# A change to a kernel

A Trainium2 kernel in raw Bass. Each change is traced through the code before it is run; then its result is given, and at the end why.

## The inputs

From the reference program:

~~~python
kernel_name = 'mk_gnn_preln_d2_gnn_r8_e4f5ab'
~~~

The reference program's inputs, by name, type and shape:

~~~text
x: float32 [6250, 96]
src: int32 [106250]
dst: int32 [106250]
L0_gnn_qW: float32 [96, 96]
L0_gnn_kW: float32 [96, 96]
L0_gnn_vW: float32 [96, 96]
L1_gnn_W_gcn: float32 [96, 96]
L1_gnn_b_gcn: float32 [96]
L1_gnn_W_lin: float32 [96, 96]
L1_gnn_b_lin: float32 [96]
~~~

## The kernel

This version passes the check below. Parts that the changes do not touch are left out, as marked.

~~~python
from contextlib import ExitStack
import concourse.bass as bass
from concourse import mybir
ALU = mybir.AluOpType
ACT = mybir.ActivationFunctionType
AX = mybir.AxisListType
F32 = mybir.dt.float32
BF16 = mybir.dt.bfloat16
I32 = mybir.dt.int32
U8 = mybir.dt.uint8
P = 128
HEADS = 4
EPS = 1e-5
CLIP = 10.0
GRP = 4
# ... lines 16 to 22 stand in the diff
    def __call__(self, ins):
        ins.then_inc(self.sem, 1)
        self.n += 1
    def wait(self, but=0):
        if self.n > but:
            self.eng.wait_ge(self.sem, self.n - but)
    def link(self, ins):
        self(ins)
        self.wait()
def gnn_kernel(nc, x, src, dst, qW, kW, vW, W_gcn, b_gcn, W_lin, b_lin, out):
    N, D = x.shape
    E = src.shape[0]
    DH = D // HEADS
    MSG = D + HEADS
    NB = -(-N // P)
    NS = NB + 1
    FULL = N // P
    REST = N - FULL * P
    NCOL = -(-E // (P * TPI)) * TPI
    LAST = E - (P - 1) * NCOL
    PAD_KEY = NB * P
    NT = -(-((E + NB * (P - 1)) // P) // TPI) * TPI
    NTP = NT + TPI
    GROUPS = NT // P + 1
    TAIL = NT - (GROUPS - 1) * P
    HT = NTP // 2
    ITERS = NT // TPI
    LANE = 1024
    HALF = LANE // 2
# ... lines 52 to 61 stand in the diff
    assert NS == 5 * PER and PER == 2 * UNIT
    BACK = P * NCOL // LANE
    ctx = ExitStack()
    with ctx:
        def sb(name, shape, dt=F32):
            return ctx.enter_context(nc.sbuf_tensor(name, shape, dt))
        def ps(name):
            return ctx.enter_context(nc.psum_tensor(name, [P, 512], F32))
        def sem(name):
# ... lines 71 to 76 stand in the diff
        Q = sb("Q", [P, NS, D])
        T1 = sb("T1", [P, NS, D])
        sums = sb("sums", [P, NS, MSG])
        G = sb("G", [P, NS, D])
        gf = G[:, :, :].rearrange("p b d -> p (b d)")
        back_pair = gf[:, 0:2 * LANE].bitcast(I32).rearrange("p (c k) -> p c k", k=2)
        nxt_i = gf[:, 2 * LANE:2 * LANE + NCOL].bitcast(I32)
        sign_out = gf[:, 2 * LANE + NCOL:2 * LANE + 2 * NCOL].bitcast(BF16).rearrange("p (k c) -> p k c", k=2)
        src_i = sb("src_i", [P, NCOL], I32)
        dst_i = sb("dst_i", [P, NCOL], I32)
        bkt_b = sb("bkt_b", [P, NT], BF16)
        low_b = sb("low_b", [P, NT], BF16)
        pair1 = sb("pair1", [P, NCOL, 2], I32)
# ... lines 90 to 98 stand in the diff
        over = sb("over", [P, 2, NB])
        rows = sb("rows", [P, GROUPS, 2 * P], I32)
        rows_f = sb("rows_f", [P, 2 * P])
# ... lines 102 to 113 stand in the diff
        iota_n = sb("iota_n", [P, P])
        iota_b = sb("iota_b", [P, P], BF16)
        diff = sb("diff", [P, P])
        ident = sb("ident", [P, P])
        ident_b = sb("ident_b", [P, P], BF16)
        ones = sb("ones", [P, P])
        zero_b = sb("zero_b", [P, P], BF16)
# ... lines 121 to 137 stand in the diff
        var = sb("var", [P, NS])
        rstd = sb("rstd", [P, NS])
# ... lines 140 to 159 left out
        psA = [ps("psA0"), ps("psA1")]
        psB = [ps("psB0"), ps("psB1")]
        turned_hot = [psA[n][:, 0:GRP * P // 2].bitcast(BF16) for n in range(2)]
# ... lines 163 to 168 stand in the diff
        s_pads = sem("pads_set")
# ... lines 170 to 175 stand in the diff
        s_begun = sem("begun_made")
        s_tile = sem("tile_data_on_pe")
        s_tiled = sem("tile_data_kept")
        s_vf = sem("vector_chain_unsorted")
        s_stat = sem("inverse_roots0")
# ... lines 181 to 189 left out
        s_lane = [[sem(f"lane_done{k}{h}") for h in range(2)] for k in range(2)]
        s_plain = [[sem(f"signs_off{k}{h}") for h in range(2)] for k in range(2)]
        s_turn = [[sem(f"sort_turned{k}{h}") for h in range(2)] for k in range(2)]
# ... lines 193 to 200 stand in the diff
        s_root = [sem("root0"), sem("root1")]
# ... lines 202 to 213 left out
        s_rows = sem("rows_loaded")
# ... lines 215 to 217 left out
        s_edge0 = sem("edges0_unpacked")
# ... lines 219 to 231 left out
        s_msg = sem("messages_made")
# ... lines 233 to 241 left out
        def wide(t, b0, b1):
            return t[:, b0:b1].rearrange("p (b a) -> p b a", a=1).to_broadcast([P, b1 - b0, D])
        block = ctx.enter_context(nc.Block())
        @block.sync
        def _(sp):
# ... lines 247 to 256 left out
            def store_table(k, table):
                blocks = table.rearrange("(b p) w -> p b w", p=P)
                with sp.Fori(0, NS // PER) as i:
                    for u in range(2):
                        sp.wait_ge(s_pkv[k], i * PER + (u + 1) * UNIT)
                        at = i * PER + u * UNIT
                        sp.dma_start(blocks[:, bass.ds(at, UNIT), :],
# ... lines 264 to 269 stand in the diff
                full = min(b1, FULL)
                sp.dma_start(out[b0 * P:full * P, :].rearrange("(b p) d -> p b d", p=P), T1[:, b0:full, :]).then_inc(s_out, 16)
            sp.dma_start(out[FULL * P:N, :], T1[0:REST, FULL, :]).then_inc(s_out, 16)
            sp.wait_ge(s_out, 16 * (len(CHUNKS) + 1))
        @block.gpsimd
        def _(pool):
            nc.gpsimd.iota(iota_t, [[1, NTP]], base=0, channel_multiplier=0,
                           allow_small_or_imprecise_dtypes=True).then_inc(s_iota, 1)
            nc.gpsimd.iota(iota_n[:], [[1, P]], base=0, channel_multiplier=0,
                           allow_small_or_imprecise_dtypes=True).then_inc(s_iota, 1)
            nc.gpsimd.iota(diff[:], [[1, P]], base=0, channel_multiplier=-1,
# ... lines 281 to 296 stand in the diff
                        pool.wait_ge(s_idx[k], i * GPI + (g + 1))
                        if not first:
                            pool.wait_ge(free, i * GPI + (g + 1 - GPI))
                        pool.sem_inc(s_pool, 1)
                        for j in range(GRP):
                            n = g * GRP + j
                            nc.gpsimd.indirect_dma_start(
                                out=got[:, n, 0:width], out_offset=None, in_=table,
                                in_offset=bass.IndirectOffsetOnAxis(ap=idx_ring[:, n:n + 1], axis=0)).then_inc(s_got[k][g], 16)
                one(0, True)
                if after_first:
                    after_first()
                with pool.Fori(1, ITERS) as i:
                    one(i, False)
            def stage_tiles(k):
                def one(i, first):
                    for u in range(2):
# ... lines 314 to 316 left out
                        if not first:
                            pool.wait_ge(s_pT[k], i * PER + ((u + 1) * UNIT - PER))
                            pool.sem_inc(s_pool, 1)
                        nc.gpsimd.tensor_copy(stage[:, u, :, :].rearrange("p b d -> p (b d)"),
                                              H[:, bass.ds(i * PER + u * UNIT, UNIT), :].rearrange("p b d -> p (b d)")
                                              ).then_inc(s_pstage[k], 1)
# ... lines 323 to 328 stand in the diff
            nc.gpsimd.tensor_scalar(H[:, :, :], H[:, :, :], 0.0, None, ALU.max).then_inc(s_act[0], 1)
# ... lines 330 to 338 stand in the diff
            gathers(1, g_table, D, s_part[1])
            for n, (b0, b1) in enumerate(CHUNKS):
                pool.wait_ge(s_mish, n + 1)
                nc.gpsimd.tensor_tensor(T1[:, b0:b1, :], T1[:, b0:b1, :], X[:, b0:b1, :], ALU.add).then_inc(s_fin, 1)
        @block.scalar
        def _(act):
# ... lines 345 to 352 left out
            def root_of(k, n):
                cut = bass.ds(n * PER, PER) if k else slice(0, NS)
                act.wait_ge(s_var[k], n + 1)
                nc.scalar.activation(rstd[:, cut], var[:, cut], ACT.Sqrt).then_inc(s_root[k], 1)
# ... lines 357 to 363 stand in the diff
                    for h in range(2):
                        cut = slice(h * HALF, (h + 1) * HALF)
                        act.wait_ge(s_lane[k][h], s + 1)
                        nc.scalar.activation(plain[:, cut], keys[0][:, cut], ACT.Copy,
                                             scale=signs[:, s:s + 1]).then_inc(s_plain[k][h], 1)
                    for h in range(2):
                        cut = slice(h * HALF, (h + 1) * HALF)
                        act.wait_ge(s_back[k][h], s + 1)
# ... lines 372 to 378 stand in the diff
                        act.wait_ge(s_pmm[k], b - 1)
                    nc.scalar.copy(hT[:, j % 2, :], psA[j % 2][0:D, 0:P]).then_inc(s_phT[k], 1)
                def products(b, j, i, first):
                    bank = psB[j % 2]
                    act.wait_ge(s_pmm[k], b + 1)
                    nc.scalar.copy(Q[:, bass.ds(b, 1), :].rearrange("p a d -> p (a d)"),
                                   bank[:, D:2 * D] if k else bank[:, 0:D]).then_inc(s_pq[k], 1)
                    if k == 0:
                        if j % UNIT == 0 and not first:
                            act.wait_ge(s_tab[k][j // UNIT], i * 16)
                        nc.scalar.copy(kv_stage[:, j, :], bank[:, D:3 * D]).then_inc(s_pkv[k], 1)
                    else:
                        nc.scalar.activation(G[:, bass.ds(b, 1), :].rearrange("p a d -> p (a d)"), bank[:, 0:D], ACT.Copy,
                                             scale=dinv[:, bass.ds(b, 1)]).then_inc(s_pkv[k], 1)
                def chunk(i, first=False, last=False):
                    keep_turned(i * PER, 0, first)
                    for j in range(PER):
                        if j + 1 < PER:
                            keep_turned(i * PER + (j + 1), j + 1, first)
# ... lines 398 to 415 stand in the diff
                sort_turns(0, lambda s: None)
                act.wait_ge(s_pair, 2)
                act.dma_start(list1[0:BACK * LANE, :].rearrange("(p c) k -> p (c k)", p=BACK),
                              back_pair[0:BACK, :, :].rearrange("p c k -> p (c k)")).then_inc(s_list1, 16)
            with act.Else():
# ... lines 421 to 435 stand in the diff
                for g in range(GPI):
# ... lines 437 to 462 left out
            with act.Fori(1, ITERS) as i:
                attention(i, False)
            act.wait_ge(s_degr, 1)
            nc.scalar.activation(root[:], deg[:], ACT.Sqrt).then_inc(s_degroot, 1)
# ... lines 467 to 473 stand in the diff
            with act.Fori(0, ITERS) as i:
# ... lines 475 to 477 left out
            for n, (b0, b1) in enumerate(CHUNKS):
                act.wait_ge(s_y, n + 1)
                nc.scalar.activation(H[:, b0:b1, :], G[:, b0:b1, :], ACT.Exp).then_inc(s_ye, 1)
# ... lines 481 to 490 stand in the diff
                        for n in range(TURNS):
                            c = h * HALF + n * P
                            mm = nc.tensor.transpose(psA[h][:, n:P * TURNS:TURNS], plain[:, c:c + P], ident[:])
                        mm.then_inc(s_turn[k][h], 1)
                    for h in range(2):
                        pe.wait_ge(s_cross[k][h], s + 1)
                        for n in range(TURNS):
# ... lines 498 to 513 stand in the diff
                    if not (first and j < 2):
                        pe.wait_ge(s_phT[k], b - 1)
                    nc.tensor.transpose(psA[j % 2][0:D, 0:P], stage[:, j // UNIT, j % UNIT, :], ident[:]).then_inc(s_pT[k], 1)
                def chunk(i, first):
                    turn(i * PER, 0, i, first)
                    for j in range(PER):
                        b = i * PER + j
                        if j + 1 < PER:
                            turn(b + 1, j + 1, i, first)
                        pe.wait_ge(s_phT[k], b + 1)
                        if not (first and j < 2):
# ... lines 525 to 554 stand in the diff
                    mm = nc.tensor.transpose(turned_hot[g % 2][:, j * P:(j + 1) * P], hot_b[:, g, j, :], ident_b[:])
                mm.then_inc(s_hotp, 1)
# ... lines 557 to 567 left out
            def attention(i, first):
                buckets = load_buckets(i * TPI + (LEAD + GRP), TPI)
                for g in range(GPI):
# ... lines 571 to 589 left out
                    mm.then_inc(s_part[0], 1)
            pe.wait_ge(s_tiled, 1)
# ... lines 592 to 594 left out
            queries(0, load_buckets(LEAD, GRP), 0)
# ... lines 596 to 602 stand in the diff
                if g >= 2:
                    pe.wait_ge(s_rowk, g - 1)
                nc.tensor.transpose(psA[g % 2][:, 0:T], rows_f[0:T, 0:2 * P:2], ident[0:T, 0:T])
                nc.tensor.transpose(psA[g % 2][:, P:P + T], rows_f[0:T, 1:2 * P:2],
                                    ident[0:T, 0:T]).then_inc(s_rowT, 1)
# ... lines 608 to 623 left out
        def _(dve):
# ... lines 625 to 627 left out
            nc.vector.memset(X[:, FULL:NS, :], 0.0)
            nc.vector.memset(ones[:], 1.0)
# ... lines 630 to 659 stand in the diff
                    if after:
# ... lines 661 to 682 left out
                for lev in range(1, IN_LANE):
                    start = max(ready)
                    ready = [start, start]
                    for e in reversed(range(lev)):
# ... lines 687 to 692 stand in the diff
                ready = [c.n, c.n]
                for s in range(ACROSS + 1):
# ... lines 695 to 720 left out
                    for e, h in steps:
                        src_b = (start_at + (IN_LANE - 2 - e)) % 2
                        cut = slice(h * HALF, (h + 1) * HALF)
                        assert e > 0 or src_b == 1
# ... lines 725 to 756 stand in the diff
                v.link(nc.vector.tensor_scalar(mean[:, cut], mean[:, cut], 1.0 / D, None, ALU.mult))
                return nc.vector.tensor_tensor(H[:, cut, :], X[:, cut, :], wide(mean, b0, b1), ALU.subtract)
            def variance(k, b0, b1):
                cut = slice(b0, b1)
                v.link(nc.vector.tensor_reduce(var[:, cut], T1[:, cut, :], AX.X, ALU.add))
                nc.vector.tensor_scalar(var[:, cut], var[:, cut], 1.0 / D, EPS, ALU.mult, ALU.add).then_inc(s_var[k], 1)
            def inverse_root(k, b0, b1, n=0):
                dve.wait_ge(s_root[k], n + 1)
                return nc.vector.reciprocal(rstd[:, b0:b1], rstd[:, b0:b1])
            dve.wait_ge(s_edges, 16 * 6)
# ... lines 767 to 837 stand in the diff
                    T = P if g < GROUPS - 1 else TAIL
                    if g < GROUPS:
                        if g >= 1:
                            dve.wait_ge(s_rowT, g)
                        nc.vector.tensor_copy(rows_f[0:T, :], rows[0:T, g, :]).then_inc(s_rowf, 1)
                    if g >= 1:
                        T = P if g - 1 < GROUPS - 1 else TAIL
# ... lines 845 to 1023 left out
~~~

## The check

Each version is built for the chip and then run in the instruction-level simulator with its race detector on. The run must end, and the outputs must be finite and agree with the reference within bounds. A version can fail by a data race, a semaphore race, a deadlock, NaN or inf, wrong values, a read of memory that it has not written, or a refusal by the build. The simulator fills memory that was never written with NaN and refuses most reads of bytes that still belong to an earlier tile.

## Change 1, to the kernel above

~~~diff
--- before.py
+++ after.py
@@ -16,7 +16,9 @@
 GPI = 4
 LEAD = 2 * GRP
 TPI = GRP * GPI
-PARTNER_BITS, LOW_BITS, BUCKET_AT, NORMAL_BIT = 13, 7, 21, 27
+NODE_BITS, NORMAL_BIT = 13, 27
+LOW_BITS = 7
+ANY_NODE = (1 << NODE_BITS) - 1
 class Chain:
     def __init__(self, eng, sem):
         self.eng, self.sem, self.n = eng, sem, 0
@@ -52,10 +54,12 @@
     IN_LANE = LANE.bit_length() - 1
     ACROSS = P.bit_length() - 1
     TURNS = HALF // P
-    NEVER = (1 << NORMAL_BIT) | (NB << BUCKET_AT) | (1 << (PARTNER_BITS + LOW_BITS))
-    assert 0 < LAST <= NCOL and HT <= 512 and 0 < TAIL < P and NCOL <= NT
-    assert NCOL + NB <= LANE and NT <= LANE and NS * P <= 1 << PARTNER_BITS and NS < 64
-    assert GROUPS * P <= NTP and P * NCOL % LANE == 0
+    NEVER = (1 << NORMAL_BIT) | (ANY_NODE << NODE_BITS)
+    SIDE = 64
+    FIRST_ROWS = 4
+    assert 0 < LAST <= NCOL and HT + GROUPS <= 512 and 0 < TAIL < P and NCOL <= NT
+    assert NCOL <= LANE and NS * P <= ANY_NODE and NS < SIDE and -(-E // P) + NB - 1 <= NT
+    assert GROUPS * P <= NTP and P * NCOL % LANE == 0 and FIRST_ROWS < GROUPS <= 2 * FIRST_ROWS
     PER = NS // 5
     UNIT = PER // 2
     CHUNKS = [(b, b + PER) for b in range(0, NS, PER)]
@@ -71,6 +75,7 @@
             return ctx.enter_context(nc.semaphore(name))
         kv_table = nc.dram_tensor("kv_table", [NS * P, 2 * D], F32, kind="Internal").ap()
         g_table = nc.dram_tensor("g_table", [NS * P, D], F32, kind="Internal").ap()
+        list0 = nc.dram_tensor("list0", [P * NCOL], I32, kind="Internal").ap()
         list1 = nc.dram_tensor("list1", [P * NCOL, 2], I32, kind="Internal").ap()
         X = sb("X", [P, NS, D])
         H = sb("H", [P, NS, D])
@@ -90,9 +95,7 @@
         t1f = T1[:, :, :].rearrange("p b d -> p (b d)")
         keys = [t1f[:, n * LANE:(n + 1) * LANE] for n in range(2)]
         plain = t1f[:, 2 * LANE:3 * LANE]
-        pads_i = sb("pads_i", [P, NB], I32)
-        pad_on = sb("pad_on", [P, NB], I32)
-        lane_i = sb("lane_i", [P, NB], I32)
+        lane_i = sb("lane_i", [P, 1], I32)
         signs = sb("signs", [P, ACROSS + 1])
         sign_i = sb("sign_i", [P, ACROSS + 1], I32)
         bounds = sb("bounds", [P, NB])
@@ -102,12 +105,12 @@
         key_l = sb("key_l", [P, NTP])
         partner = sb("partner", [P, NTP], I32)
         base1 = sb("base1", [P, NTP])
-        packed = sb("packed", [P, NT], I32)
+        node_i = sb("node_i", [P, NT], I32)
         tile_b0 = sb("tile_b0", [1, LEAD + NTP], I32)
         tile_b1 = sb("tile_b1", [1, LEAD + NTP], I32)
         tile_iota = sb("tile_iota", [P, GROUPS])
-        tile_row = sb("tile_row", [P, GROUPS])
-        tile_row_i = sb("tile_row_i", [P, GROUPS], I32)
+        tile_row = sb("tile_row", [P, 2, GROUPS])
+        tile_row_i = sb("tile_row_i", [P, 2, GROUPS], I32)
         sums_flat = sums[:, :, :].rearrange("p b m -> p (b m)")
         iota_t = sums_flat[:, 0:NTP]
         begun = sums_flat[:, NTP:2 * NTP]
@@ -121,17 +124,15 @@
         qkv_w = sb("qkv_w", [D, 3 * D])
         gl_w = sb("gl_w", [D, 2 * D])
         bias2 = sb("bias2", [P, 2, D])
-        above = sb("above", [P, NS + 1])
-        n_all = sb("n_all", [P, NS])
-        n_tile = sb("n_tile", [P, NS])
-        n_tile_i = sb("n_tile_i", [P, NS], I32)
-        tile_end = sb("tile_end", [P, NS])
-        first_row = sb("first_row", [P, NS + 1])
-        next_row = sb("next_row", [P, NS + 1])
-        start_i = sb("start_i", [P, NS + 1], I32)
-        shift = sb("shift", [P, NS])
-        cols = sb("cols", [NS, 2])
-        need = sb("need", [P, NB])
+        above = sb("above", [P, 2, NS + 1])
+        n_all = sb("n_all", [P, 2, NS])
+        n_tile = sb("n_tile", [P, 2, NS])
+        first_row = sb("first_row", [P, 2, NS + 1])
+        next_row = sb("next_row", [P, 2, NS + 1])
+        start_i = sb("start_i", [P, 2, NS + 1], I32)
+        tile_end = sb("tile_end", [P, 2, SIDE])
+        shift = sb("shift", [P, 2, SIDE])
+        cols = sb("cols", [P, 2])
         flag = sb("flag", [P, 2])
         flag_i = sb("flag_i", [1, 1], I32)
         mean = sb("mean", [P, NS])
@@ -163,6 +164,7 @@
         psC = [ps("psC0"), ps("psC1")]
         psD = ps("psD")
         psE = ps("psE")
+        bucket_ps = [psC, [psD, psE]]
         s_edges = sem("edges_loaded")
         s_x = sem("x_loaded")
         s_w = sem("weights_loaded")
@@ -170,6 +172,12 @@
         s_iota = sem("iota_made")
         s_const = sem("constants_made")
         s_a = sem("counts_made")
+        s_rowidx = sem("tile_rows_made")
+        s_list0 = sem("list0_written")
+        s_rows0 = [sem("rows0_loaded_a"), sem("rows0_loaded_b")]
+        s_turned0 = sem("rows0_turned")
+        s_chain_rows = sem("tile_rows_float")
+        s_pln = sem("layer_norm0_chain")
         s_above = sem("counts_on_pe")
         s_cols = sem("rows_for_columns")
         s_colT = sem("columns_turned")
@@ -193,8 +201,6 @@
         s_cross = [[sem(f"cross_done{k}{h}") for h in range(2)] for k in range(2)]
         s_back = [[sem(f"sort_back{k}{h}") for h in range(2)] for k in range(2)]
         s_signed = [[sem(f"signs_on{k}{h}") for h in range(2)] for k in range(2)]
-        s_final = sem("sorted_turned")
-        s_packed = sem("sorted_kept")
         s_pair = sem("pairs_made")
         s_list1 = sem("list1_written")
         s_var = [sem("variance0"), sem("variance1")]
@@ -264,6 +270,11 @@
                                      G[:, bass.ds(at, UNIT), :] if k else
                                      kv_stage[:, u * UNIT:(u + 1) * UNIT, :]).then_inc(s_tab[k][u], 16)
             store_table(0, kv_table)
+            for h in range(2):
+                sp.wait_ge(s_lane[1][h], ACROSS + 1)
+                cut = slice(h * HALF, (h + 1) * HALF)
+                sp.dma_start(list0.rearrange("(p c) -> p c", c=LANE)[:, cut],
+                             keys[0][0:BACK, cut].bitcast(I32)).then_inc(s_list0, 16)
             store_table(1, g_table)
             for n, (b0, b1) in enumerate(CHUNKS):
                 sp.wait_ge(s_fin, n + 1)
@@ -281,16 +292,19 @@
                            allow_small_or_imprecise_dtypes=True).then_inc(s_iota, 1)
             nc.gpsimd.iota(tile_iota[:], [[P, GROUPS]], base=0, channel_multiplier=1,
                            allow_small_or_imprecise_dtypes=True).then_inc(s_iota, 1)
-            nc.gpsimd.iota(pads_i[:], [[1, NB]], base=0, channel_multiplier=0).then_inc(s_iota, 1)
-            nc.gpsimd.iota(lane_i[:], [[0, NB]], base=0, channel_multiplier=1).then_inc(s_iota, 1)
-            def gather_lists():
-                pool.wait_ge(s_list1, 16)
-                pool.wait_ge(s_tiled, 1)
+            nc.gpsimd.iota(lane_i[:], [[0, 1]], base=0, channel_multiplier=1).then_inc(s_iota, 1)
+            def gather_list(k):
+                pool.wait_ge(s_rowidx, 1)
                 for g in range(GROUPS):
                     T = P if g < GROUPS - 1 else TAIL
                     nc.gpsimd.indirect_dma_start(
-                        out=rows[0:T, g, :], out_offset=None, in_=list1.rearrange("(r l) k -> r (l k)", l=P),
-                        in_offset=bass.IndirectOffsetOnAxis(ap=tile_row_i[0:T, g:g + 1], axis=0)).then_inc(s_rows, 16)
+                        out=rows[0:T, g, :] if k else rows[0:T, g, 0:P], out_offset=None,
+                        in_=list1.rearrange("(r l) k -> r (l k)", l=P) if k else list0.rearrange("(r l) -> r l", l=P),
+                        in_offset=bass.IndirectOffsetOnAxis(ap=tile_row_i[0:T, k, g:g + 1], axis=0)
+                    ).then_inc(s_rows if k else s_rows0[g // FIRST_ROWS], 16)
+            def gather_list1():
+                pool.wait_ge(s_list1, 16)
+                gather_list(1)
             def gathers(k, table, width, free, after_first=None):
                 def one(i, first):
                     for g in range(GPI):
@@ -323,6 +337,24 @@
                 one(0, True)
                 with pool.Fori(1, NS // PER) as i:
                     one(i, False)
+            pool.wait_ge(s_x, 32)
+            chain = Chain(pool, s_pln)
+            def row_sums(total, values):
+                n, at = D // 2, values
+                while n > 3:
+                    chain.link(nc.gpsimd.tensor_tensor(Q[:, :, 0:n], at[:, :, 0:n], at[:, :, n:2 * n], ALU.add))
+                    n, at = n // 2, Q
+                chain.link(nc.gpsimd.tensor_tensor(Q[:, :, 0:3], Q[:, :, 0:3], Q[:, :, 3:6], ALU.add))
+                column = total[:].rearrange("p (b a) -> p b a", a=1)
+                chain.link(nc.gpsimd.tensor_tensor(column, Q[:, :, 0:1], Q[:, :, 1:2], ALU.add))
+                chain.link(nc.gpsimd.tensor_tensor(column, column, Q[:, :, 2:3], ALU.add))
+            assert D == 96
+            row_sums(mean, X)
+            chain.link(nc.gpsimd.tensor_scalar(mean[:], mean[:], 1.0 / D, None, ALU.mult))
+            chain.link(nc.gpsimd.tensor_tensor(H[:, :, :], X[:, :, :], wide(mean, 0, NS), ALU.subtract))
+            chain.link(nc.gpsimd.tensor_tensor(Q[:, :, :], H[:, :, :], H[:, :, :], ALU.mult))
+            row_sums(var, Q)
+            nc.gpsimd.tensor_scalar(var[:], var[:], 1.0 / D, EPS, ALU.mult, ALU.add).then_inc(s_var[0], 1)
             pool.wait_ge(s_stat, 1)
             nc.gpsimd.tensor_tensor(H[:, :, :], H[:, :, :], wide(rstd, 0, NS), ALU.mult).then_inc(s_scaled, 1)
             pool.wait_ge(s_scaled, 1)
@@ -330,9 +362,11 @@
             pool.wait_ge(s_act[0], 1)
             stage_tiles(0)
             nc.gpsimd.tensor_tensor(X[:, :, :], X[:, :, :], H[:, :, :], ALU.add).then_inc(s_xh, 1)
+            pool.wait_ge(s_list0, 32)
+            gather_list(0)
             for h in range(2):
                 pool.wait_ge(s_tab[0][h], 16 * (NS // PER))
-            gathers(0, kv_table, 2 * D, s_msg, gather_lists)
+            gathers(0, kv_table, 2 * D, s_msg, gather_list1)
             stage_tiles(1)
             for h in range(2):
                 pool.wait_ge(s_tab[1][h], 16 * (NS // PER))
@@ -357,7 +391,7 @@
             def count_above(k, key_i, buckets):
                 for b in buckets:
                     a.wait(1)
-                    a(nc.scalar.activation(sign_out[:, b % 2, :], key_i[:], ACT.Sign, bias=bounds[:, b:b + 1],
+                    a(nc.scalar.activation(sign_out[:, a.n % 2, :], key_i[:], ACT.Sign, bias=bounds[:, b:b + 1],
                                            accum_out=over[:, k, b:b + 1]))
             def sort_turns(k, between):
                 for s in range(ACROSS):
@@ -372,7 +406,7 @@
                         nc.scalar.activation(keys[0][:, cut], psB[h][:, :], ACT.Copy,
                                              scale=signs[:, s + 1:s + 2]).then_inc(s_signed[k][h], 1)
                     between(s)
-            def project(k):
+            def projection(k):
                 def keep_turned(b, j, first):
                     act.wait_ge(s_pT[k], b + 1)
                     if not (first and j < 2):
@@ -398,18 +432,16 @@
                         products(i * PER + j, j, i, first)
                         if k and j == UNIT and not last:
                             root_of(1, i + 1)
-                chunk(0, first=True)
-                with act.Fori(1, NS // PER - 1) as i:
-                    chunk(i)
-                chunk(NS // PER - 1, last=True)
+                return chunk
             def feed(k, i, g):
                 nc.scalar.copy(idx_ring[:, g * GRP:(g + 1) * GRP],
                                partner[:, bass.ds(i * TPI + g * GRP, GRP)]).then_inc(s_idx[k], 1)
             act.wait_ge(s_const, 1)
             act.wait_ge(s_edges, 16 * 6)
-            count_above(0, src_i, range(NB // 2))
+            count_above(0, src_i, range(NB))
+            early = NB // 2
+            count_above(1, dst_i, range(early))
             root_of(0, 0)
-            count_above(0, src_i, range(NB // 2, NB))
             act.wait_ge(s_flag, 1)
             unsorted = act.value_load(flag_i[0:1, 0:1], min_val=0, max_val=1)
             with act.If(unsorted > 0):
@@ -421,15 +453,14 @@
                 act.wait_ge(s_pair, 1)
                 act.dma_start(list1[0:P * NCOL, :].rearrange("(p c) k -> p (c k)", p=P),
                               pair1[:, :, :].rearrange("p c k -> p (c k)")).then_inc(s_list1, 16)
-            project(0)
-            sort_turns(1, lambda s: count_above(1, dst_i, range(s * NB // ACROSS, (s + 1) * NB // ACROSS)))
-            for h in range(2):
-                act.wait_ge(s_final, h + 1)
-                rows_used = NT // (2 * TURNS)
-                nc.scalar.copy(
-                    packed[:].bitcast(F32).rearrange("l (p n) -> l p n", n=2 * TURNS)[:, :, h * TURNS:(h + 1) * TURNS],
-                    psA[h][:, :].rearrange("l (p n) -> l p n", n=TURNS)[:, 0:rows_used, :]).then_inc(s_packed, 1)
-            act.wait_ge(s_edge0, 1)
+            project_chunk = projection(0)
+            def between(s):
+                if s < len(CHUNKS):
+                    project_chunk(s, s == 0)
+                    count_above(1, dst_i, range(early + s * (NB - early) // len(CHUNKS),
+                                                early + (s + 1) * (NB - early) // len(CHUNKS)))
+            sort_turns(1, between)
+            act.wait_ge(s_edge0, 2)
             for g in range(GPI):
                 feed(0, 0, g)
             def attention(i, first):
@@ -467,7 +498,11 @@
             root_of(1, 0)
             act.wait_ge(s_dinv, 1)
             act.wait_ge(s_list1, 16)
-            project(1)
+            project_chunk = projection(1)
+            project_chunk(0, first=True)
+            with act.Fori(1, len(CHUNKS) - 1) as i:
+                project_chunk(i)
+            project_chunk(len(CHUNKS) - 1, last=True)
             act.wait_ge(s_rowk, GROUPS)
             for g in range(GPI):
                 feed(1, 0, g)
@@ -481,10 +516,7 @@
         @block.tensor
         def _(pe):
             pe.wait_ge(s_const, 1)
-            def above_bounds(k):
-                pe.wait_ge(s_a, (k + 1) * NB)
-                nc.tensor.matmul((psE if k else psC[0])[:, 0:NB], ones[:], over[:, k, :], start=True, stop=True).then_inc(s_above, 1)
-            def sort_turns(k):
+            def sort_turns(k, between):
                 for s in range(ACROSS):
                     for h in range(2):
                         pe.wait_ge(s_plain[k][h], s + 1)
@@ -498,16 +530,16 @@
                             mm = nc.tensor.transpose(psB[h][:, n * P:(n + 1) * P], turned[0][:, h, n:P * TURNS:TURNS],
                                                      ident[:])
                         mm.then_inc(s_back[k][h], 1)
+                    between(s)
             pe.wait_ge(s_flagd, 1)
             nc.tensor.matmul(psD[:, 0:1], ones[:], flag[:, 0:1], start=True, stop=True).then_inc(s_flagp, 1)
-            above_bounds(0)
             pe.wait_ge(s_flag, 1)
             unsorted = pe.value_load(flag_i[0:1, 0:1], min_val=0, max_val=1)
             with pe.If(unsorted > 0):
-                sort_turns(0)
+                sort_turns(0, lambda s: None)
             with pe.Else():
                 pe.wait_ge(s_flag, 1)
-            def project(k, weights, width):
+            def projection(k, weights, width):
                 def turn(b, j, i, first):
                     if j % UNIT == 0:
                         pe.wait_ge(s_pstage[k], i * 2 + (j // UNIT + 1))
@@ -525,30 +557,42 @@
                             pe.wait_ge(s_pkv[k], b - 1)
                         nc.tensor.matmul(psB[j % 2][:, 0:width], hT[:, j % 2, :], weights[:, 0:width],
                                          start=True, stop=True).then_inc(s_pmm[k], 1)
-                chunk(0, True)
-                with pe.Fori(1, NS // PER) as i:
-                    chunk(i, False)
+                return chunk
             pe.wait_ge(s_w, 16 * 7)
-            project(0, qkv_w, 3 * D)
-            sort_turns(1)
-            above_bounds(1)
+            project_chunk = projection(0, qkv_w, 3 * D)
+            def between(s):
+                if s < len(CHUNKS):
+                    project_chunk(s, s == 0)
+                if s == len(CHUNKS) - 1:
+                    pe.wait_ge(s_a, 2 * NB)
+                    nc.tensor.matmul(psE[:, 0:2 * NB], ones[:], over[:, :, :].rearrange("p k b -> p (k b)"),
+                                     start=True, stop=True).then_inc(s_above, 1)
+                if s == len(CHUNKS):
+                    pe.wait_ge(s_cols, 2)
+                    nc.tensor.transpose(psE[:, P:2 * P], tile_end[:, :, :].rearrange("p k b -> p (k b)"), ident[:])
+                    nc.tensor.transpose(psE[:, 2 * P:3 * P], shift[:, :, :].rearrange("p k b -> p (k b)"),
+                                        ident[:]).then_inc(s_colT, 1)
+                if s == len(CHUNKS) + 1:
+                    pe.wait_ge(s_begun, 1)
+                    for k in range(2):
+                        side = slice(k * SIDE, k * SIDE + NB)
+                        for m in range(2):
+                            nc.tensor.matmul(bucket_ps[k][m][:, 0:HT], ones[side, :], begun[side, m * HT:(m + 1) * HT],
+                                             start=True, stop=True)
+                        for g in range(GROUPS):
+                            mm = nc.tensor.matmul(bucket_ps[k][0][:, HT + g:HT + g + 1],
+                                                  begun[side, g * P:(g + 1) * P], cols[side, 1:2], start=True, stop=True)
+                    mm.then_inc(s_tile, 1)
+            assert len(CHUNKS) + 1 < ACROSS
+            sort_turns(1, between)
             for h in range(2):
-                pe.wait_ge(s_lane[1][h], ACROSS + 1)
-                for n in range(TURNS):
-                    c = h * HALF + n * P
-                    mm = nc.tensor.transpose(psA[h][:, n:P * TURNS:TURNS], keys[0][:, c:c + P], ident[:])
-                mm.then_inc(s_final, 1)
-            pe.wait_ge(s_cols, 1)
-            nc.tensor.transpose(psE[0:NS, 128:256], tile_end[:], ident[:])
-            nc.tensor.transpose(psE[0:NS, 256:384], shift[:], ident[:]).then_inc(s_colT, 1)
-            pe.wait_ge(s_begun, 1)
-            for m in range(2):
-                nc.tensor.matmul(psC[m][:, 0:HT], ones[0:NB, :], begun[0:NB, m * HT:(m + 1) * HT],
-                                 start=True, stop=True)
-            for g in range(GROUPS):
-                mm = nc.tensor.matmul(psD[:, g:g + 1], begun[0:NB, g * P:(g + 1) * P], cols[0:NB, 1:2],
-                                      start=True, stop=True)
-            mm.then_inc(s_tile, 1)
+                n_rows = FIRST_ROWS if h == 0 else GROUPS - FIRST_ROWS
+                pe.wait_ge(s_rows0[h], 16 * n_rows)
+                for n in range(n_rows):
+                    g = h * FIRST_ROWS + n
+                    T = P if g < GROUPS - 1 else TAIL
+                    mm = nc.tensor.transpose(psA[h][:, n * P:n * P + T], rows[0:T, g, 0:P].bitcast(F32), ident[0:T, 0:T])
+                mm.then_inc(s_turned0, 1)
             def turn_hot(g, G0):
                 pe.wait_ge(s_hot[0], G0 + 1)
                 for j in range(GRP):
@@ -596,7 +640,10 @@
             attention(0, True)
             with pe.Fori(1, ITERS) as i:
                 attention(i, False)
-            project(1, gl_w, 2 * D)
+            project_chunk = projection(1, gl_w, 2 * D)
+            project_chunk(0, True)
+            with pe.Fori(1, len(CHUNKS)) as i:
+                project_chunk(i, False)
             for g in range(GROUPS):
                 T = P if g < GROUPS - 1 else TAIL
                 pe.wait_ge(s_rowf, g + 1)
@@ -630,30 +677,25 @@
             nc.vector.memset(zero_b[:], 0.0).then_inc(s_pads, 1)
             nc.vector.memset(bkt_b[:, NCOL:NT], 63.0)
             v.link(nc.vector.memset(low_b[:, NCOL:NT], 255.0))
-            dve.wait_ge(s_iota, 6)
+            dve.wait_ge(s_iota, 5)
             nc.vector.tensor_scalar(ident[:], diff[:], 0.0, None, ALU.is_equal)
             nc.vector.tensor_scalar(ident_b[:], diff[:], 0.0, None, ALU.is_equal)
             nc.vector.tensor_copy(iota_b[:], iota_n[:])
             for lev in range(ACROSS + 1):
-                nc.vector.tensor_scalar(sign_i[:, lev:lev + 1], lane_i[:, 0:1], lev, 1, ALU.arith_shift_right, ALU.bitwise_and)
-            v.link(nc.vector.tensor_scalar(pads_i[:], pads_i[:], BUCKET_AT, NEVER & ~(63 << BUCKET_AT),
-                                           ALU.logical_shift_left, ALU.bitwise_or))
+                ins = nc.vector.tensor_scalar(sign_i[:, lev:lev + 1], lane_i[:, 0:1], lev, 1, ALU.arith_shift_right,
+                                              ALU.bitwise_and)
+            v.link(ins)
             v.link(nc.vector.tensor_scalar(signs[:], sign_i[:], 2.0, -1.0, ALU.mult, ALU.add))
             v.link(nc.vector.memset(signs[:, ACROSS:ACROSS + 1], 1.0))
             nc.vector.tensor_scalar(bounds[:], iota_n[:, 0:NB], -float(P), 0.5 - P, ALU.mult, ALU.add).then_inc(s_const, 1)
             dve.wait_ge(s_const, 1)
             def pack(key, partner_of):
                 ki = keys[0].bitcast(I32)
-                kj = keys[1].bitcast(I32)
-                v.link(nc.vector.memset(ki[:, NCOL:LANE], NEVER))
-                v.link(nc.vector.tensor_scalar(kj[:, 0:NCOL], key[:], LOW_BITS, BUCKET_AT,
-                                               ALU.logical_shift_right, ALU.logical_shift_left))
-                v.link(nc.vector.tensor_scalar(ki[:, 0:NCOL], key[:], P - 1, PARTNER_BITS,
-                                               ALU.bitwise_and, ALU.logical_shift_left))
-                v.link(nc.vector.tensor_tensor(kj[:, 0:NCOL], kj[:, 0:NCOL], partner_of[:], ALU.bitwise_or))
-                v.link(nc.vector.tensor_tensor(ki[:, 0:NCOL], ki[:, 0:NCOL], kj[:, 0:NCOL], ALU.bitwise_or))
-                v.link(nc.vector.tensor_scalar(ki[:, 0:NCOL], ki[:, 0:NCOL], 1 << NORMAL_BIT, None, ALU.bitwise_or))
-            def sort(k):
+                nc.vector.memset(ki[:, NCOL:LANE], NEVER)
+                v.link(nc.vector.tensor_scalar(ki[:, 0:NCOL], key[:], NODE_BITS, 1 << NORMAL_BIT,
+                                               ALU.logical_shift_left, ALU.bitwise_or))
+                v.link(nc.vector.tensor_tensor(ki[:, 0:NCOL], ki[:, 0:NCOL], partner_of[:], ALU.bitwise_or))
+            def sort(k, between):
                 c = Chain(dve, s_chain[k])
                 at = 0
                 def order(src_ap, dst_ap, k_, outer, descending, after, upper=None, done=None):
@@ -687,6 +729,7 @@
                         for d in range(2):
                             ready[d] = order(keys[at], keys[1 - at], 1 << e, 1 << lev, 1 - d, ready[d])
                         at = 1 - at
+                between(-1)
                 dve.wait_ge(s_chain[k], max(ready))
                 c(nc.vector.tensor_scalar(keys[1 - at], keys[at], signs[:, 0:1], None, ALU.mult))
                 at = 1 - at
@@ -725,32 +768,34 @@
                         ready[h] = order(keys[src_b][:, cut], keys[1 - src_b][:, cut], 1 << e, 0, None, ready[h],
                                          done=None if e else s_lane[k][h])
                     at = 0
-            def edges_above(k):
-                dve.wait_ge(s_above, k + 1)
-                v.link(nc.vector.memset(above[:], 0.0))
-                v.link(nc.vector.memset(above[:, 0:1], float(P * NCOL)))
-                v.link(nc.vector.tensor_scalar(above[:, 1:NS], (psE if k else psC[0])[:, 0:NB], 0.5, 0.5 * P * NCOL, ALU.mult, ALU.add))
-                v.link(nc.vector.tensor_tensor(n_all[:], above[:, 0:NS], above[:, 1:NS + 1], ALU.subtract))
-            def padding_needed():
-                edges_above(0)
-                v.link(nc.vector.tensor_scalar(n_tile_i[:], n_all[:], float(P - 1), None, ALU.add))
-                v.link(nc.vector.tensor_scalar(n_tile_i[:], n_tile_i[:], LOW_BITS, None, ALU.arith_shift_right))
-                v.link(nc.vector.tensor_copy(n_tile[:], n_tile_i[:]))
-                v.link(nc.vector.scalar_tensor_tensor(out=need[:], in0=n_tile[:, 0:NB], scalar=float(P), in1=n_all[:, 0:NB],
-                                                      op0=ALU.mult, op1=ALU.subtract))
+                    between(s)
             def shared_rows():
-                edges_above(1)
-                v.link(nc.vector.tensor_scalar(above[:], above[:], -1.0, float(P * NCOL), ALU.mult, ALU.add))
+                dve.wait_ge(s_above, 1)
+                for t in (tile_end, shift):
+                    nc.vector.memset(t[:, :, :], 0.0)
+                v.link(nc.vector.memset(above[:, :, :], 0.0))
+                v.link(nc.vector.memset(above[:, :, 0:1], float(P * NCOL)))
+                v.link(nc.vector.tensor_scalar(above[:, :, 1:NS], psE[:, 0:2 * NB].rearrange("p (k b) -> p k b", k=2),
+                                               0.5, 0.5 * P * NCOL, ALU.mult, ALU.add))
+                v.link(nc.vector.tensor_tensor(n_all[:, :, :], above[:, :, 0:NS], above[:, :, 1:NS + 1], ALU.subtract))
+                v.link(nc.vector.tensor_scalar(above[:, :, :], above[:, :, :], -1.0, float(P * NCOL), ALU.mult, ALU.add))
                 for out_t, add in ((first_row, 0.0), (next_row, float(P - 1))):
-                    v.link(nc.vector.tensor_scalar(start_i[:], above[:], add, None, ALU.add))
-                    v.link(nc.vector.tensor_scalar(start_i[:], start_i[:], LOW_BITS, None, ALU.arith_shift_right))
-                    v.link(nc.vector.tensor_copy(out_t[:], start_i[:]))
-                v.link(nc.vector.tensor_tensor(n_tile[:], next_row[:, 1:NS + 1], first_row[:, 0:NS], ALU.subtract))
-                v.link(nc.vector.scalar_tensor_tensor(out=n_tile[:], in0=n_all[:], scalar=0.0, in1=n_tile[:],
-                                                      op0=ALU.is_gt, op1=ALU.mult))
-                v.link(nc.vector.tensor_tensor(shift[:], first_row[:, 1:NS + 1], first_row[:, 0:NS], ALU.subtract))
-                v.link(nc.vector.tensor_tensor(shift[:], shift[:], n_tile[:], ALU.subtract))
-                nc.vector.tensor_tensor_scan(tile_end[:], ones[:, 0:NS], n_tile[:], 0.0, ALU.mult, ALU.add).then_inc(s_cols, 1)
+                    v.link(nc.vector.tensor_scalar(start_i[:, :, :], above[:, :, :], add, None, ALU.add))
+                    v.link(nc.vector.tensor_scalar(start_i[:, :, :], start_i[:, :, :], LOW_BITS, None, ALU.arith_shift_right))
+                    v.link(nc.vector.tensor_copy(out_t[:, :, :], start_i[:, :, :]))
+                v.link(nc.vector.tensor_tensor(n_tile[:, :, :], next_row[:, :, 1:NS + 1], first_row[:, :, 0:NS], ALU.subtract))
+                v.link(nc.vector.scalar_tensor_tensor(out=n_tile[:, :, :], in0=n_all[:, :, :], scalar=0.0,
+                                                      in1=n_tile[:, :, :], op0=ALU.is_gt, op1=ALU.mult))
+                v.link(nc.vector.tensor_tensor(shift[:, :, 0:NS], first_row[:, :, 1:NS + 1], first_row[:, :, 0:NS], ALU.subtract))
+                v.link(nc.vector.tensor_tensor(shift[:, :, 0:NS], shift[:, :, 0:NS], n_tile[:, :, :], ALU.subtract))
+                for k in range(2):
+                    nc.vector.tensor_tensor_scan(tile_end[:, k, 0:NS], ones[:, 0:NS], n_tile[:, k, :], 0.0,
+                                                 ALU.mult, ALU.add).then_inc(s_cols, 1)
+            def buckets_begun():
+                dve.wait_ge(s_colT, 1)
+                v.link(nc.vector.tensor_copy(cols[:, 0:1], psE[:, P:P + 1]))
+                v.link(nc.vector.tensor_copy(cols[:, 1:2], psE[:, 2 * P:2 * P + 1]))
+                nc.vector.tensor_scalar(begun, iota_t, cols[:, 0:1], None, ALU.is_ge).then_inc(s_begun, 1)
             def mean_off(b0, b1):
                 cut = slice(b0, b1)
                 v.link(nc.vector.tensor_reduce(mean[:, cut], X[:, cut, :], AX.X, ALU.add))
@@ -767,71 +812,72 @@
             di = gotf[:, 0:LANE].bitcast(I32)
             dj = gotf[:, LANE:2 * LANE].bitcast(I32)
             v.link(nc.vector.tensor_scalar(di[:, 0:NCOL], dst_i[:], LOW_BITS, None, ALU.arith_shift_right))
-            v.link(nc.vector.tensor_copy(bkt_b[:, 0:NCOL], di[:, 0:NCOL]))
             v.link(nc.vector.tensor_scalar(nxt_i, nxt_i, LOW_BITS, None, ALU.arith_shift_right))
             v.link(nc.vector.tensor_tensor(dj[:, 0:NCOL], di[:, 0:NCOL], nxt_i, ALU.is_gt))
             nc.vector.tensor_reduce(flag[:, 0:1], dj[:, 0:NCOL], AX.X, ALU.add).then_inc(s_flagd, 1)
-            v.link(nc.vector.tensor_scalar(di[:, 0:NCOL], dst_i[:], P - 1, None, ALU.bitwise_and))
-            v.link(nc.vector.tensor_copy(low_b[:, 0:NCOL], di[:, 0:NCOL]))
             nc.vector.tensor_copy(pair1[:, :, 0], dst_i[:])
             nc.vector.tensor_copy(pair1[:, :, 1], src_i[:]).then_inc(s_pair, 1)
             dve.wait_ge(s_flagp, 1)
             nc.vector.tensor_scalar(flag_i[:], psD[0:1, 0:1], 1.0, None, ALU.min).then_inc(s_flag, 1)
-            dve.wait_ge(s_x, 32)
-            v.link(mean_off(0, NS))
-            v.link(nc.vector.tensor_tensor(T1[:, :, :], H[:, :, :], H[:, :, :], ALU.mult))
-            variance(0, 0, NS)
-            inverse_root(0, 0, NS).then_inc(s_stat, 1)
             dve.wait_ge(s_flag, 1)
             unsorted = dve.value_load(flag_i[0:1, 0:1], min_val=0, max_val=1)
             v0 = v
             with dve.If(unsorted > 0):
                 v = Chain(dve, s_vf)
                 pack(dst_i, src_i)
-                sort(0)
+                sort(0, lambda s: None)
                 for h in range(2):
                     dve.wait_ge(s_lane[0][h], ACROSS + 1)
-                ki, kj = keys[0].bitcast(I32), keys[1].bitcast(I32)
-                v.link(nc.vector.tensor_scalar(back_pair[:, :, 1], ki, (1 << PARTNER_BITS) - 1, None, ALU.bitwise_and))
-                v.link(nc.vector.tensor_scalar(kj, ki, BUCKET_AT, 63, ALU.logical_shift_right, ALU.bitwise_and))
-                v.link(nc.vector.tensor_scalar(kj, kj, LOW_BITS, None, ALU.logical_shift_left))
-                v.link(nc.vector.tensor_scalar(ki, ki, PARTNER_BITS, P - 1, ALU.logical_shift_right, ALU.bitwise_and))
-                nc.vector.tensor_tensor(back_pair[:, :, 0], ki, kj, ALU.bitwise_or).then_inc(s_pair, 1)
+                ki = keys[0].bitcast(I32)
+                nc.vector.tensor_scalar(back_pair[:, :, 1], ki, ANY_NODE, None, ALU.bitwise_and)
+                nc.vector.tensor_scalar(back_pair[:, :, 0], ki, NODE_BITS, ANY_NODE,
+                                        ALU.logical_shift_right, ALU.bitwise_and).then_inc(s_pair, 1)
                 dve.wait_ge(s_pair, 2)
             with dve.Else():
                 dve.wait_ge(s_flag, 1)
             v = v0
             pack(src_i, dst_i)
-            padding_needed()
-            v.link(nc.vector.tensor_tensor(pad_on[:], need[:], lane_i[:], ALU.is_gt))
-            v.link(nc.vector.copy_predicated(keys[0][:, NCOL:NCOL + NB], pad_on[:], pads_i[:].bitcast(F32)))
-            sort(1)
-            shared_rows()
-            dve.wait_ge(s_packed, 2)
-            nc.vector.tensor_scalar(partner[:, 0:NT], packed[:], (1 << PARTNER_BITS) - 1, None, ALU.bitwise_and)
-            nc.vector.memset(partner[:, NT:NTP], 0)
-            v.link(nc.vector.tensor_scalar(tile_b0[:, LEAD:LEAD + NT], packed[0:1, :], BUCKET_AT, 63,
-                                           ALU.logical_shift_right, ALU.bitwise_and))
+            def between(s):
+                if s < 0:
+                    inverse_root(0, 0, NS).then_inc(s_stat, 1)
+                if s == len(CHUNKS):
+                    shared_rows()
+                if s == len(CHUNKS) + 1:
+                    buckets_begun()
+            sort(1, between)
+            dve.wait_ge(s_tile, 1)
+            for k in range(2):
+                nc.vector.tensor_tensor(tile_row[:, k, :], bucket_ps[k][0][:, HT:HT + GROUPS],
+                                        tile_iota[:], ALU.add).then_inc(s_chain_rows, 1)
+            dve.wait_ge(s_chain_rows, 2)
+            nc.vector.tensor_scalar(tile_row_i[:, :, :], tile_row[:, :, :], float(NCOL - 1), None, ALU.min
+                                    ).then_inc(s_rowidx, 1)
             nc.vector.memset(tile_b0[:, 0:LEAD], NB)
             nc.vector.memset(tile_b1[:, 0:LEAD], NB)
-            nc.vector.memset(tile_b0[:, LEAD + NT:LEAD + NTP], NB)
-            v.link(nc.vector.tensor_scalar(packed[:], packed[:], PARTNER_BITS, 2 * P - 1,
-                                           ALU.logical_shift_right, ALU.bitwise_and))
-            v.link(nc.vector.tensor_copy(key_l[:, 0:NT], packed[:]))
-            nc.vector.memset(key_l[:, NT:NTP], float(2 * P)).then_inc(s_edge0, 1)
-            dve.wait_ge(s_colT, 1)
-            v.link(nc.vector.tensor_copy(cols[:, 0:1], psE[0:NS, 128:129]))
-            v.link(nc.vector.tensor_copy(cols[:, 1:2], psE[0:NS, 256:257]))
-            nc.vector.tensor_scalar(begun[0:NS, :], iota_t[0:NS, :], cols[:, 0:1], None, ALU.is_ge).then_inc(s_begun, 1)
-            dve.wait_ge(s_tile, 1)
             for m in range(2):
                 half = slice(m * HT, (m + 1) * HT)
-                nc.vector.tensor_scalar(base1[:, half], psC[m][:, 0:HT], float(P), None, ALU.mult)
-                nc.vector.tensor_copy(tile_b1[:, LEAD + m * HT:LEAD + (m + 1) * HT], psC[m][0:1, 0:HT])
-            v.link(nc.vector.tensor_tensor(tile_row[:], psD[:, 0:GROUPS], tile_iota[:], ALU.add))
-            nc.vector.tensor_scalar(tile_row_i[:], tile_row[:], float(NCOL - 1), None, ALU.min).then_inc(s_tiled, 1)
+                nc.vector.tensor_scalar(key_l[:, half], psC[m][:, 0:HT], -float(P), None, ALU.mult)
+                nc.vector.tensor_scalar(base1[:, half], bucket_ps[1][m][:, 0:HT], float(P), None, ALU.mult)
+                nc.vector.tensor_copy(tile_b0[:, LEAD + m * HT:LEAD + (m + 1) * HT], psC[m][0:1, 0:HT])
+                ins = nc.vector.tensor_copy(tile_b1[:, LEAD + m * HT:LEAD + (m + 1) * HT], bucket_ps[1][m][0:1, 0:HT])
+            ins.then_inc(s_tiled, 1)
             dve.wait_ge(s_tiled, 1)
+            v.link(nc.vector.tensor_scalar(di[:, 0:NCOL], dst_i[:], LOW_BITS, None, ALU.arith_shift_right))
+            v.link(nc.vector.tensor_copy(bkt_b[:, 0:NCOL], di[:, 0:NCOL]))
+            v.link(nc.vector.tensor_scalar(di[:, 0:NCOL], dst_i[:], P - 1, None, ALU.bitwise_and))
+            v.link(nc.vector.tensor_copy(low_b[:, 0:NCOL], di[:, 0:NCOL]))
+            nc.vector.memset(partner[:, NT:NTP], 0)
+            nc.vector.memset(key_l[:, NT:NTP], float(2 * P))
             nc.vector.memset(sums[:, :, :], 0.0).then_inc(s_add[0], 1)
+            for h in range(2):
+                at = slice(h * FIRST_ROWS * P, min((h + 1) * FIRST_ROWS * P, NT))
+                turned_keys = psA[h][:, 0:at.stop - at.start].bitcast(I32)
+                dve.wait_ge(s_turned0, h + 1)
+                nc.vector.tensor_scalar(partner[:, at], turned_keys, ANY_NODE, None, ALU.bitwise_and)
+                v.link(nc.vector.tensor_scalar(node_i[:, at], turned_keys, NODE_BITS, ANY_NODE,
+                                               ALU.logical_shift_right, ALU.bitwise_and))
+                nc.vector.tensor_tensor(key_l[:, at], key_l[:, at], node_i[:, at], ALU.add).then_inc(s_edge0, 1)
+            dve.wait_ge(s_edge0, 2)
             def keep_rows(base):
                 dve.wait_ge(s_rows, 16 * GROUPS)
                 for g in range(GROUPS + 1):
~~~

### Trace

1. Hunks in order.
- Constants: key is `NORMAL_BIT | node << 13 | partner`; new `NEVER`, `SIDE = 64`, `FIRST_ROWS = 4`.
- DRAM `list0`; tile-row tables gain a side axis k; `node_i` replaces `packed`; `bucket_ps = [psC, [psD, psE]]`.
- New semaphores `s_rowidx`, `s_list0`, `s_rows0`, `s_turned0`, `s_chain_rows`, `s_pln`; `s_final`, `s_packed` go.
- SP: stores `keys[0]` to `list0`.
- Pool: five iotas, `gather_list(k)`, layer norm 0 through `Q`, `mean`, `H`, `var`.
- ACT: `sign_out` slot by `a.n % 2`; projection 0 and the dst counts interleaved into sort 1; `s_edge0` wait 2.
- PE: projection and bucket matmuls interleaved into sort 1 (psA to psE); `rows` transposed into psA.
- DVE: `pack`, `between` hooks, two-sided `shared_rows`, `buckets_begun`, `tile_row_i`, unpacking from psA.

2. Numbers. ACROSS = 7, IN_LANE = 10, TURNS = 4, len(CHUNKS) = 5, D = 96. NT and NB depend on N and E, the first sizes of x and src. The asserts give 5 to 8 GROUPS and NS < 64.

3. Pool layer norm. n = 48, 24, 12, 6 run the loop; after 6, `Q[0:6]` holds the sums, n = 3 ends it, then 3+3 and two column adds. In `row_sums(var, Q)` the first add reads `Q[48:96]` and writes `Q[0:48]`. Every op is `chain.link`ed, and the last linked op precedes the `var` scale. `s_x` 32 covers X, presumably with the pad memset; those increments are left out. ACT's first write to Q follows `s_pmm`, which follows `s_pstage`, later on Pool. `T1` is no longer used for squares, so `keys` is free.

4. Does the interleave deadlock? DVE `between(-1)` needs `s_root[0]`, which needs Pool's `s_var[0]`, which needs only X. PE `between(4)` waits `s_a >= 2*NB`: ACT counts NB + early + (NB − early), the last part in its own `between(4)` after chunk 4, which PE issued before the wait. DVE calls `between(5)` at the end of its iteration 5, needing `s_above` from PE s=4. PE `between(5)` needs `s_cols` 2, which that hook gives. DVE iteration 6 needs PE s=5's main part only, then `buckets_begun` needs `s_colT`. PE `between(6)` needs `s_begun`, given. DVE iteration 7 needs ACT's `s_signed` at s=6, reached without waiting on any hook. No cycle appears.

5. psA and psB are now shared by sort 1 and projection 0. Entering the projection: PE has finished the back-transposes of stage s into psB[0] and psB[1] and runs `project_chunk(s, s == 0)`. Its first matmul writes psB[0] after `pe.wait_ge(s_phT[k], b + 1)`. That `hT` copy is issued on ACT in `between(s)`, after both `activation(keys[0][:, cut], psB[h]...)` reads. The Trainium skill, PSUM, states that ScalarE's queue is strict FIFO, so a later ACT completion covers those reads in practice; whether the detector accepts it is not printed. The `turn` into psA[0] comes after PE waited `s_cross[k][1]`, DVE having read the forward turns. The reader of psA in the cross step is left out; `turned` is produced before `s_cross`.

6. Leaving the projection: does the next sort stage overwrite a bank ACT still reads? Forward transposes of stage s+1 write psA after `s_plain >= s+2`, issued on ACT after its `project_chunk(s)`, so again queue order plus a later semaphore. psA reads were also waited directly by `s_phT` b+1 for the last b. Back-transposes into psB follow `s_cross`, downstream of the same `s_plain`. The passing code goes from `project(0)` to `sort_turns(1)` on ACT with `s_plain` as the link, and the skill's FIFO statement supports it.

7. psE. PE writes `[0:2NB]` at s=4; DVE reads it in `shared_rows`, linked, before `s_cols`; PE transposes into psE after `s_cols` 2; DVE copies `cols` (linked) before `s_begun`; PE writes `psE[:, 0:HT]` after `s_begun`. psD's flag value was read before `s_flag`, which PE waited. Each bank alternates through a semaphore.

8. Row tiles. In `between(6)`, k=0 operands start at partition 0 and write psC0, psC1; k=1 operands start at partition 64 and write psD, psE. Different row tiles, different banks, so the row-tile collision cannot arise. Each matmul has `start=True, stop=True`, which clears bits and leaves the data at `0:HT` intact. `HT + GROUPS <= 512` keeps the columns in the bank. `tile_end` and `shift` are memset before use; the unlinked memsets are followed by linked DVE ops before the partial writes. The transpose input is 128 by 128, side k landing on partitions 64k onward, matching `side`.

9. `begun` and `iota_t` alias `sums`. The `sums` memset follows `s_tile`, so PE's reads are done.

10. `list0`. SP waits `s_lane[1][h] >= 8`, the final stage, and stores `keys[0][0:BACK, cut]`; BACK·LANE = P·NCOL fills it. Pool waits 32, both DMAs, and `s_rowidx`. Row indices are clamped to NCOL − 1, inside `list0`'s NCOL rows. Is T1 rewritten before the store reads it? The next T1 writer is left out.

11. `s_rows0`. Groups 0..3 raise the first to 64, the rest raise the second to 16·(GROUPS − 4); PE waits the full totals, so each wait has one way to be met.

12. Does gather 1 overwrite `rows` while PE still reads `rows[0:T, g, 0:P]`? `gather_list1` runs after `one(0, True)`, which waits `s_idx[0]`, from ACT's `feed` after `s_edge0 >= 2`, after `s_turned0` 2. That chain closes it. The dropped `s_tiled` wait is replaced by `s_rowidx`.

13. psA after the row turns. PE writes psA[0] and psA[1] after `s_rows0`, downstream of the finished sort. DVE reads psA[h] after `s_turned0` h+1. The next psA writer is `turn_hot`, after `s_hot[0]`, made on DVE after `dve.wait_ge(s_edge0, 2)` as far as the visible order goes. With GROUPS = 8, h=1 covers columns 0 to NT − 512, all written: three full groups plus TAIL.

14. DVE tail. `key_l[:, NT:NTP]` is memset after the `s_tiled` wait, behind the earlier writes. `key_l = node − 128·bucket`: rows of another bucket fall outside 0..127, NEVER gives node 8191 and misses too. `s_edge0` now has two increments; other waiters on it, if any, are left out.

15. Partner index of padding. NEVER has partner 0. Pad edges carry a partner below NS·P, inside `kv_table`; the pad values are set in left-out lines. In the unsorted branch only `back_pair[0:BACK]` is stored, which keeps dst 8191 out of `list1`. Keys stay below 2^28, normal floats, exact through the transposes.

16. `sign_out` slot. `a.n % 2` alternates with `a.wait(1)` between uses. `a.n` is traced statically across `Fori`-free code only.

17. Weighing. No certain fault shows. The riskiest new access is the projection matmul into psB[0] right after the sort's ACT reads of that bank, closed by `pe.wait_ge(s_phT[k], b + 1)` through ScalarE's queue order rather than a direct wait; a race report there is the main remaining risk, then wrong values in the two-sided tables. The forecast is a pass.

Verdict before the run: it passes the check (chance of passing: 62 in 100).

### Result

The version passed the check.

## Why change 1 passed

A near version failed with a data race:

~~~text
PsumBankConflict: PSUM bank conflict (core 0): PE WRITE(psC0) and the earlier PE WRITE(psC0) both use PSUM bank 4, partitions 0-31, and nothing orders them: the earlier instruction is PE instruction #225 and engine PE is only synchronized with PE instructions through #208. PSUM collision: two Tensor Engine matmuls from different row tiles (stationary operands at SBUF partitions 0 and 64, tiling mode 64x128) write the same PSUM bank quadrant (partitions 0-127 and 0-127) without ordering. The PE array runs different row tiles of one tiling mode concurrently; on trn2 this is NRT error 1004 (PSUM_COLLISION) at 4 or more fp32 columns per matmul and silently wrong sums at 1-2 columns.
[cut]
~~~

From that version to this one:

~~~diff
--- before.py
+++ after.py
@@ -58,5 +58,5 @@
     SIDE = 64
     FIRST_ROWS = 4
-    assert 0 < LAST <= NCOL and HT + 2 * GROUPS <= 512 and 0 < TAIL < P and NCOL <= NT
+    assert 0 < LAST <= NCOL and HT + GROUPS <= 512 and 0 < TAIL < P and NCOL <= NT
     assert NCOL <= LANE and NS * P <= ANY_NODE and NS < SIDE and -(-E // P) + NB - 1 <= NT
     assert GROUPS * P <= NTP and P * NCOL % LANE == 0 and FIRST_ROWS < GROUPS <= 2 * FIRST_ROWS
@@ -581,5 +581,5 @@
                                              start=True, stop=True)
                         for g in range(GROUPS):
-                            mm = nc.tensor.matmul(psC[0][:, HT + k * GROUPS + g:HT + k * GROUPS + g + 1],
+                            mm = nc.tensor.matmul(bucket_ps[k][0][:, HT + g:HT + g + 1],
                                                   begun[side, g * P:(g + 1) * P], cols[side, 1:2], start=True, stop=True)
                     mm.then_inc(s_tile, 1)
@@ -848,5 +848,5 @@
             dve.wait_ge(s_tile, 1)
             for k in range(2):
-                nc.vector.tensor_tensor(tile_row[:, k, :], psC[0][:, HT + k * GROUPS:HT + (k + 1) * GROUPS],
+                nc.vector.tensor_tensor(tile_row[:, k, :], bucket_ps[k][0][:, HT:HT + GROUPS],
                                         tile_iota[:], ALU.add).then_inc(s_chain_rows, 1)
             dve.wait_ge(s_chain_rows, 2)
~~~

The riskiest place is PE's `between(s)` at `s == len(CHUNKS) + 1`. It issues two sets of matmuls back to back, with no wait between them. For k = 0 the operands `ones[side, :]` and `begun[side, ...]` start at partition 0; for k = 1 they start at `SIDE` = 64. These are different row tiles. The Trainium skill, PSUM, states that two TensorE writes from different row tiles of one tiling mode must not meet in one bank and quadrant, and that on trn2 this raises error 1004 or gives silently wrong sums at 1 to 2 columns. The message states the same rule.

`bucket_ps = [psC, [psD, psE]]` keeps the sides apart, psC0 and psC1 for side 0, psD and psE for side 1, and the row-offset matmul writes `bucket_ps[k][0][:, HT + g:HT + g + 1]`: psC0 for side 0, psD for side 1.

The near version wrote `psC[0][:, HT + k * GROUPS + g:...]` for both sides. The message names two PE writes to psC0, bank 4, with stationary operands at partitions 0 and 64; likely the first k = 1 offset matmul against a k = 0 write. Disjoint columns did not help, since the rule is per bank and quadrant. The DVE read moved to `bucket_ps[k][0][:, HT:HT + GROUPS]` to match. A chip run: not run.

The trace in hindsight. Step 8 decided it: the partition-0 side writes psC0 and psC1, the partition-64 side psD and psE. Step 17 did not name this as the riskiest access. One clause of step 4 is false: ACT's `s_signed` at s=6 is not reached without waiting on a hook. It follows `s_back` from PE's stage 6, and PE issues that stage only after its `between(5)` has waited for `s_cols` 2 from DVE's `shared_rows`. DVE has run that hook by then, so the step's conclusion of no cycle stands. The pass settles, for the simulator, the doubt of steps 5, 6 and 17 about psA and psB shared by sort 1 and projection 0, and the doubt about wrong values in the two-sided tables. Steps 3, 5, 10, 13, 14 and 15 rested in part on left-out lines: the `s_x` increments, the cross-step reader of psA, the next `T1` writer, the maker of `s_hot[0]`, other `s_edge0` waiters and the pad values.

To carry over. When a change stacks two problems on the partition axis so that back-to-back matmuls take operands from different start partitions (here 0 and 64), list the PSUM bank of every output per side. Disjoint columns of one bank and quadrant are not enough without an ordering between the row tiles of one tiling mode.
